# A change to a kernel

A Trainium2 kernel in Tile. Each change is traced through the code before it is run; then its result is given, and at the end why.

## The inputs

From the reference program:

~~~python
kernel_name = 'mk_gnn_ffn_d4_gnn_r16_cf23c2'
~~~

The reference program's inputs, by name, type and shape:

~~~text
x: float32 [625, 512]
src: int32 [10000]
dst: int32 [10000]
edge_weight: float32 [10000]
L0_gnn_W: float32 [512, 512]
L0_gnn_b: float32 [512]
L0_ffn_ln1_g: float32 [512]
L0_ffn_ln1_b: float32 [512]
L0_ffn_Wq: float32 [512, 512]
L0_ffn_bq: float32 [512]
L0_ffn_Wk: float32 [512, 512]
L0_ffn_bk: float32 [512]
L0_ffn_Wv: float32 [512, 512]
L0_ffn_bv: float32 [512]
L0_ffn_Wo: float32 [512, 512]
L0_ffn_bo: float32 [512]
L0_ffn_gate_W: float32 [512, 8]
L0_ffn_gate_b: float32 [8]
L0_ffn_W1: float32 [8, 512, 2048]
L0_ffn_b1: float32 [8, 2048]
L0_ffn_W2: float32 [8, 2048, 512]
L0_ffn_b2: float32 [8, 512]
L1_gnn_W: float32 [512, 512]
L1_gnn_b: float32 [512]
L1_ffn_ln_g: float32 [512]
L1_ffn_ln_b: float32 [512]
L1_ffn_wg_group: float32 [512, 4]
L1_ffn_wg_inner: float32 [4, 512, 8]
L1_ffn_W1: float32 [4, 8, 512, 128]
L1_ffn_b1: float32 [4, 8, 128]
L1_ffn_W2: float32 [4, 8, 128, 512]
L1_ffn_b2: float32 [4, 8, 512]
L1_ffn_gln_g: float32 [4, 512]
L1_ffn_gln_b: float32 [4, 512]
L2_gnn_gate_W: float32 [512, 4]
L2_gnn_gate_b: float32 [4]
L2_gnn_Wl: float32 [4, 2, 512, 512]
L2_gnn_bl: float32 [4, 2, 512]
L2_gnn_Wr: float32 [4, 2, 512, 512]
L2_ffn_W_ih: float32 [4, 2048, 512]
L2_ffn_W_hh: float32 [4, 2048, 512]
L2_ffn_b_ih: float32 [4, 2048]
L2_ffn_b_hh: float32 [4, 2048]
L2_ffn_W_sel: float32 [4, 1536]
L2_ffn_b_sel: float32 [4]
L3_gnn_W1: float32 [512, 1024]
L3_gnn_b1: float32 [1024]
L3_gnn_W2: float32 [1024, 512]
L3_gnn_b2: float32 [512]
L3_ffn_pos_w: float32 [512, 1, 3]
L3_ffn_pos_b: float32 [512]
L3_ffn_qkv_w: float32 [1536, 512]
L3_ffn_qkv_b: float32 [1536]
L3_ffn_wo_w: float32 [512, 512]
L3_ffn_wo_b: float32 [512]
~~~

## The kernel

This version passes the check below. Parts that the changes do not touch are left out, as marked.

~~~python
from contextlib import ExitStack
import concourse.bass as bass
import concourse.tile as tile
from concourse import mybir
from concourse.bass import ds
from concourse._compat import with_exitstack
F32 = mybir.dt.float32
F16 = mybir.dt.float16
BF16 = mybir.dt.bfloat16
I32 = mybir.dt.int32
U32 = mybir.dt.uint32
AF = mybir.ActivationFunctionType
ALU = mybir.AluOpType
AX = mybir.AxisListType
ET = mybir.EngineType
PSUM = bass.MemoryType.PSUM
DRAM = bass.MemoryType.DRAM
N, D, P, NT = 625, 512, 125, 5
KC = D // 128
HALVES = ((0, 313), (313, 312))
EDGES = 10000
EC = EDGES // P
EPS = 1e-5
NEG = -3.0e38
FAR = -1.0e30
HEADS = 8
STEPS = 25
BLOCKS = N // STEPS
class Ctx:
    def __init__(self, tc, ins, out, stack):
        self.tc, self.nc, self.ins, self.out = tc, tc.nc, ins, out
        nc = tc.nc
        pool = lambda name, bufs, **k: stack.enter_context(tc.tile_pool(name=name, bufs=bufs, **k))
        self.keep = pool("keep", 1)
        self.weights = pool("weights", 3)
        self.small = pool("small", 2)
        self.dram = pool("scratch", 1, space=DRAM)
        self.iota = self.keep.tile([128, N], F32, name="iota")
        nc.gpsimd.iota(self.iota, pattern=[[1, N]], base=0, channel_multiplier=0,
                       allow_small_or_imprecise_dtypes=True)
        part = self.keep.tile([128, 1], F32, name="part")
        nc.gpsimd.iota(part, pattern=[[0, 1]], base=0, channel_multiplier=1,
                       allow_small_or_imprecise_dtypes=True)
        self.ident = self.keep.tile([128, 128], F32, name="ident")
        nc.vector.tensor_scalar(self.ident, self.iota[:, :128], part, None, op0=ALU.is_equal)
        self.ones = self.keep.tile([128, 128], F32, name="ones")
        nc.vector.memset(self.ones, 1.0)
        self.x = self.keep.tile([P, NT, D], F32, name="x")
        nc.sync.dma_start(self.x, ins["x"].rearrange("(t p) d -> p t d", p=P))
        self.graph = {
            k: self.dram.tile([P, NT, N], F32, name=f"graph_{k}") for k in ("weighted", "mean", "sym")
        }
    def weight(self, src, a):
        t = self.weights.tile([128, 2048], F32, name="w")
        v = t.rearrange("p (a b) -> p a b", a=a)
        self.nc.sync.dma_start(v, src)
        return v
    def row_bcast(self, pool, src, n, name, bufs=None):
        t = pool.tile([128, n], F32, name=name, **({"bufs": bufs} if bufs else {}))
        self.nc.scalar.dma_start(t, bass.AP(tensor=src.tensor, offset=src.offset, ap=[[0, 128], [1, n]]))
        return t
    def columns(self, pool, ps, src, n, name):
        rows = self.small.tile([128, 128], F32, name="rows")
        self.nc.scalar.dma_start(rows[:n], src)
        return self.flip(pool, ps, rows, n, name)
    def flip(self, pool, ps, rows, n, name):
        pt = ps.tile([128, 512], F32, name="pt")
        self.nc.tensor.transpose(pt[:, :n], rows[:n], self.ident[:n, :n])
        t = pool.tile([128, n], F32, name=name)
        self.nc.vector.tensor_copy(t, pt[:, :n])
        return t
    def rsqrt(self, out, v, shape):
        nc = self.nc
        s = self.small.tile(shape, F32, name="rs_s", tag=f"rs_s{shape[-1]}")
        nc.scalar.activation(s, v, AF.Sqrt)
        nc.vector.reciprocal(out, s)
        nc.vector.tensor_mul(s, out, out)
        nc.vector.tensor_mul(s, s, v)
        nc.vector.tensor_scalar(s, s, -0.5, 1.5, op0=ALU.mult, op1=ALU.add)
        nc.vector.tensor_mul(out, out, s)
    def layernorm(self, dst, src, g=None, b=None):
        nc = self.nc
        st = self.small.tile([P, NT, 6], F32, name="ln_st")
        mv = self.small.tile([P, NT, 2], F32, name="ln_mv")
        for t in range(NT):
            nc.vector.bn_stats(st[:, t], src[:, t])
            nc.vector.bn_aggr(mv[:, t], st[:, t])
        v = self.small.tile([P, NT], F32, name="ln_v")
        nc.vector.tensor_scalar_add(v, mv[:, :, 1], EPS)
        r = self.small.tile([P, NT], F32, name="ln_r")
        self.rsqrt(r, v, [P, NT])
        for t in range(NT):
            nc.vector.tensor_scalar(dst[:, t], src[:, t], mv[:, t, 0:1], r[:, t:t + 1],
                                    op0=ALU.subtract, op1=ALU.mult)
            if g is not None:
                nc.gpsimd.tensor_mul(dst[:, t], dst[:, t], g[:P])
                nc.gpsimd.tensor_add(dst[:, t], dst[:, t], b[:P])
    def feature_major(self, ps, dst, src):
        nc = self.nc
        for t in range(NT):
            pt = ps.tile([128, 512], F32, name="pt")
            for k in range(KC):
                nc.tensor.transpose(pt[:, k * P:(k + 1) * P], src[:, t, k * 128:(k + 1) * 128],
                                    self.ident[:P, :P])
            self.copy(t, dst[:, :, t * P:(t + 1) * P], pt[:, :KC * P].rearrange("p (k n) -> p k n", k=KC))
    def copy(self, turn, dst, src):
        if turn % 2:
            self.nc.scalar.copy(dst, src)
        else:
            self.nc.vector.tensor_copy(dst, src)
    def top8(self, values, n, pool):
        nc = self.nc
        mx = pool.tile([P, n, 8], F32, name="top_v")
        at = pool.tile([P, n, 8], U32, name="top_i")
        for i in range(n):
            nc.vector.max(mx[:, i], values[:, i])
            nc.vector.max_index(at[:, i], mx[:, i], values[:, i])
        atf = pool.tile([P, n, 8], F32, name="top_f")
        nc.vector.tensor_copy(atf, at)
        return mx, atf
    def one_hot(self, out, atf, i, weight, n):
        nc = self.nc
        cols = self.iota[:P, None, :8].to_broadcast([P, n, 8])
        nc.vector.tensor_tensor(out, cols, atf[:, :, i:i + 1].to_broadcast([P, n, 8]), ALU.is_equal)
        nc.vector.tensor_tensor(out, out, weight.to_broadcast([P, n, 8]), ALU.mult)
    def load_graph(self, pool, kind):
        m = pool.tile([P, NT, N], F32, name=f"m_{kind}")
        self.nc.sync.dma_start(m, self.graph[kind])
        return m
    def aggregate(self, out, m, t, h, start=True, stop=True):
        for s in range(NT):
            self.nc.tensor.matmul(out, m[:, s, t * P:(t + 1) * P], h[:, s, :],
                                  start=start and s == 0, stop=stop and s == NT - 1)
    def aggregate_T(self, ps, dst, m, h):
        for f in range(KC):
            for i, (n0, w) in enumerate(HALVES):
                pa = ps.tile([128, 512], F32, name="pa")
                for s in range(NT):
                    self.nc.tensor.matmul(pa[:, :w], h[:, s, f * 128:(f + 1) * 128], m[:, s, n0:n0 + w],
                                          start=s == 0, stop=s == NT - 1)
                self.copy(i, dst[:, f, n0:n0 + w], pa[:, :w])
    def linear(self, out, xT, t, w, start=True, stop=True):
        k_n = w.shape[1]
        for k in range(k_n):
            self.nc.tensor.matmul(out, xT[:, k, t * P:(t + 1) * P], w[:, k, :],
                                  start=start and k == 0, stop=stop and k == k_n - 1)
    def linear_T(self, out, xT, n0, w, wt, c, start=True, stop=True):
        k_n = wt.shape[1]
        for k in range(k_n):
            self.nc.tensor.matmul(out, wt[:, k, c * 128:(c + 1) * 128], xT[:, k, n0:n0 + w],
                                  start=start and k == 0, stop=stop and k == k_n - 1)
    def attention(self, qT, kT, v, oT, scale, topk):
        nc, tc = self.nc, self.tc
        with ExitStack() as st:
            E = st.enter_context
            work = E(tc.tile_pool(name="att", bufs=2))
            stat = E(tc.tile_pool(name="att_stat", bufs=4))
            ps_s = E(tc.tile_pool(name="att_ps_s", bufs=2, space=PSUM))
            ps_t = E(tc.tile_pool(name="att_ps_t", bufs=1, space=PSUM))
            ps_o = E(tc.tile_pool(name="att_ps_o", bufs=2, space=PSUM))
            for h in range(HEADS):
                c, r = h // 2, (h % 2) * 64
                pT = work.tile([P, NT, N], F32, name="pT")
                for t in range(NT):
                    s = ps_s.tile([P, 1024], F32, name="s")
# ... lines 166 to 168 left out
                    m8 = stat.tile([P, 8], F32, name="m8")
                    nc.vector.max(m8, s[:, :N])
                    nm = stat.tile([P, 1], F32, name="nm")
                    nc.vector.tensor_scalar_mul(nm, m8[:, 0:1], -scale)
                    p = work.tile([P, N], F32, name="p")
                    tot = stat.tile([P, 1], F32, name="tot")
                    if topk:
                        nc.scalar.activation(p, s[:, :N], AF.Exp, bias=nm, scale=scale)
                        rest = work.tile([P, N], F32, name="rest")
                        nc.vector.match_replace(rest, m8, s[:, :N], NEG)
                        n8 = stat.tile([P, 8], F32, name="n8")
# ... lines 180 to 185 left out
                    rt = stat.tile([P, 1], F32, name="rt")
                    nc.vector.reciprocal(rt, tot)
                    nc.gpsimd.tensor_scalar(p, p, rt, None, op0=ALU.mult)
                    pt = ps_t.tile([P, 2, 512], F32, name="ptr")
# ... lines 190 to 195 left out
                for i, (n0, w) in enumerate(HALVES):
                    o = ps_o.tile([128, 512], F32, name="o")
# ... lines 198 to 201 left out
def graph_and_L0_gnn(C):
    nc, tc, I = C.nc, C.tc, C.ins
    W0, W1 = 512, N - 512
    with ExitStack() as st:
        E = st.enter_context
        pool = E(tc.tile_pool(name="g", bufs=1))
        hot = E(tc.tile_pool(name="g_hot", bufs=4))
        pse = E(tc.tile_pool(name="g_ps", bufs=1, space=PSUM))
        ps = E(tc.tile_pool(name="g_ps2", bufs=1, space=PSUM))
        src = pool.tile([P, 2, EC], I32, name="edge_i")
        nc.sync.dma_start(src[:, 0], I["src"].rearrange("(p c) -> p c", p=P))
        nc.sync.dma_start(src[:, 1], I["dst"].rearrange("(p c) -> p c", p=P))
        ew = pool.tile([P, EC], F32, name="edge_w")
        nc.sync.dma_start(ew, I["edge_weight"].rearrange("(p c) -> p c", p=P))
        ef = pool.tile([P, 2, EC], F32, name="edge_f")
        nc.vector.tensor_copy(ef, src)
        iota = pool.tile([P, N], F16, name="iota16")
        nc.vector.tensor_copy(iota, C.iota[:P])
        part = pool.tile([P, 3, EC], F32, name="part")
        short = pool.tile([P, EC], BF16, name="short")
# ... lines 222 to 226 left out
        count = pool.tile([P, NT, N], F32, name="count")
        weighted = pool.tile([P, NT, N], F32, name="weighted")
        def edge_pass(dst, columns, between):
            wide = [pse.tile([P, W0], F32, name=f"wide{t}") for t in range(NT)]
            rest = [pse.tile([P, 4, 128], F32, name=f"rest{i}") for i in range(2)]
            for c in range(EC):
                hs = hot.tile([P, N], BF16, name="hot_src")
# ... lines 234 to 246 left out
        def hot_dst(c, k=None):
            hd = hot.tile([P, N], BF16, name="hot_dst", tag=f"hot_dst{k}")
            if k is None:
                nc.vector.tensor_scalar(hd, iota, ef[:, 1, c:c + 1], None, op0=ALU.is_equal)
            else:
                nc.vector.tensor_scalar(hd, iota, ef[:, 1, c:c + 1], part[:, k, c:c + 1],
                                        op0=ALU.is_equal, op1=ALU.mult)
            return hd
        edge_pass(count, lambda c: [hot_dst(c)], [])
        T = lambda shape, name: pool.tile(shape, F32, name=name)
        dcol, scol, tcol = T([P, NT], "dcol"), T([P, NT], "scol"), T([P, NT], "tcol")
        drow, inv, trow, srow = (T([P, N], k) for k in ("drow", "inv", "trow", "srow"))
        m, sym, m0 = (T([P, NT, N], k) for k in ("m", "sym", "m0"))
        xn, h = T([P, NT, D], "xn"), T([P, NT, D], "h")
        xT = T([128, KC, N], "xT")
        w = C.weight(I["L0_gnn_WT"].rearrange("(k p) n -> p k n", p=128), KC)
        bias = C.row_bcast(pool, I["L0_gnn_b"], D, "bias")
        todo = []
        do = todo.append
        def degrees():
            nc.vector.reduce_sum(dcol, count, axis=AX.X)
            nc.vector.tensor_scalar_add(dcol, dcol, 1.0)
            C.rsqrt(scol, dcol, [P, NT])
        def targets(n0, w_):
            pr = ps.tile([128, 512], F32, name="pt")
            for s in range(NT):
                nc.tensor.matmul(pr[:P, :w_], C.ones[:P, :P], count[:, s, n0:n0 + w_],
                                 start=s == 0, stop=s == NT - 1)
            nc.vector.tensor_copy(drow[:, n0:n0 + w_], pr[:P, :w_])
        def mean_row():
            nc.vector.tensor_scalar_max(inv, drow, 1.0)
            nc.vector.reciprocal(inv, inv)
        def mean(t):
            nc.gpsimd.tensor_mul(m[:, t], count[:, t], inv)
            if t == NT - 1:
                nc.sync.dma_start(C.graph["mean"], m)
        def symmetric(m, t, sq, col, row):
            nc.vector.scalar_tensor_tensor(m[:, t], count[:, t], col[:, t:t + 1], row, op0=ALU.mult, op1=ALU.mult)
            diag = m[:, t, t * P:(t + 1) * P]
            nc.vector.scalar_tensor_tensor(diag, C.ident[:P, :P], sq[:, t:t + 1], diag, op0=ALU.mult, op1=ALU.add)
        ssq, tsq = T([P, NT], "ssq"), T([P, NT], "tsq")
        def source_row(t):
            if t == 0:
                nc.vector.tensor_mul(ssq, scol, scol)
            dg = C.small.tile([P, P], F32, name="junk")
            nc.vector.tensor_scalar(dg, C.ident[:P, :P], scol[:, t:t + 1], None, op0=ALU.mult)
            pr = ps.tile([128, 512], F32, name="pt")
            nc.tensor.matmul(pr[:P, :P], C.ones[:P, :P], dg, start=True, stop=True)
            nc.vector.tensor_copy(srow[:, t * P:(t + 1) * P], pr[:P, :P])
        def target_row():
            nc.vector.tensor_scalar_add(drow, drow, 1.0)
            C.rsqrt(trow, drow, [P, N])
        def target_col():
            for t in range(NT):
                junk = C.small.tile([P, P], F32, name="junk")
                nc.vector.scalar_tensor_tensor(junk, C.ident[:P, :P], 1.0, trow[:, t * P:(t + 1) * P],
                                               op0=ALU.mult, op1=ALU.mult, accum_out=tcol[:, t:t + 1])
            nc.vector.tensor_mul(tsq, tcol, tcol)
        def target_sym(t):
            symmetric(sym, t, tsq, tcol, trow)
            if t == NT - 1:
                nc.sync.dma_start(C.graph["sym"], sym)
        def turn(t):
            pt = ps.tile([128, 512], F32, name="pt")
            for k in range(KC):
                nc.tensor.transpose(pt[:, k * P:(k + 1) * P], xn[:, t, k * 128:(k + 1) * 128], C.ident[:P, :P])
            nc.scalar.copy(xT[:, :, t * P:(t + 1) * P], pt[:, :KC * P].rearrange("p (k n) -> p k n", k=KC))
        def hidden(t):
            ph = ps.tile([128, 512], F32, name="pt")
            C.linear(ph[:P], xT, t, w)
            nc.vector.tensor_add(h[:, t], ph[:P], bias[:P])
        def layer(t):
            po = ps.tile([128, 512], F32, name="pt")
            C.aggregate(po[:P], m0, t, h)
            nc.vector.scalar_tensor_tensor(C.x[:, t], po[:P], 0.0, C.x[:, t], op0=ALU.max, op1=ALU.add)
# ... lines 322 to 340 left out
def L0_ffn(C):
    nc, tc, I = C.nc, C.tc, C.ins
    E8, FF = 8, 2048
    W = lambda name: I["L0_ffn_" + name]
    with ExitStack() as st:
        E = st.enter_context
        pool = E(tc.tile_pool(name="a", bufs=1))
        xn = pool.tile([P, NT, D], F32, name="xn")
        C.layernorm(xn, C.x)
        t_tok = pool.tile([P, NT, D], F32, name="t_tok")
        with ExitStack() as st2:
            apool = st2.enter_context(tc.tile_pool(name="aa", bufs=1))
            oT = apool.tile([128, KC, N], F32, name="oT")
            qT = apool.tile([128, KC, N], F32, name="qT")
            kT = apool.tile([128, KC, N], F32, name="kT")
            v = apool.tile([P, NT, D], F32, name="v")
            with tc.tile_pool(name="a_ps", bufs=2, space=PSUM) as ps:
                xT = apool.tile([128, KC, N], F32, name="xT")
                C.feature_major(ps, xT, xn)
                for dst, w, b in ((qT, "Wq", "bq"), (kT, "Wk", "bk")):
                    wt = C.weight(W(w).rearrange("(k p) n -> p k n", p=128), KC)
                    col = C.columns(pool, ps, W(b).rearrange("(c p) -> c p", p=128), KC, "col_" + b)
                    for c in range(KC):
                        for n0, n in HALVES:
                            pq = ps.tile([128, 512], F32, name="pq")
# ... lines 366 to 370 left out
                for t in range(NT):
                    pv = ps.tile([P, D], F32, name="pv")
# ... lines 373 to 375 left out
            with tc.tile_pool(name="a_ps2", bufs=2, space=PSUM) as ps:
                wt = C.weight(W("Wo").rearrange("(k p) n -> p k n", p=128), KC)
                bo = C.row_bcast(pool, W("bo"), D, "bias", 2)
                for t in range(NT):
                    po = ps.tile([P, D], F32, name="po")
# ... lines 381 to 386 left out
        tT = pool.tile([128, KC, N], F32, name="tT")
        sel = pool.tile([P, NT, E8], F32, name="sel")
        out = pool.tile([P, NT, D], F32, name="xn")
        with tc.tile_pool(name="a_ps3", bufs=2, space=PSUM) as ps:
            C.feature_major(ps, tT, t_tok)
            gw = pool.tile([128, KC, E8], F32, name="gw")
            nc.scalar.dma_start(gw, W("gate_W").rearrange("(k p) e -> p k e", p=128))
            gb = C.row_bcast(pool, W("gate_b"), E8, "gb")
            pg = ps.tile([P, NT, E8], F32, name="pg")
            for t in range(NT):
                C.linear(pg[:, t], tT, t, gw)
            pr = pool.tile([P, NT, E8], F32, name="probs")
            nc.vector.tensor_tensor(pr, pg, gb[:P, None, :].to_broadcast([P, NT, E8]), ALU.add)
            mx = pool.tile([P, NT], F32, name="gmax")
            nc.vector.reduce_max(mx, pr, axis=AX.X)
            nc.vector.tensor_tensor(pr, pr, mx[:, :, None].to_broadcast([P, NT, E8]), ALU.subtract)
            nc.scalar.activation(pr, pr, AF.Exp)
            nc.vector.reduce_sum(mx, pr, axis=AX.X)
            nc.vector.reciprocal(mx, mx)
            nc.vector.tensor_tensor(pr, pr, mx[:, :, None].to_broadcast([P, NT, E8]), ALU.mult)
            tv, tf = C.top8(pr, NT, pool)
            C.one_hot(sel, tf, 0, tv[:, :, 0:1], NT)
            selT = pool.tile([E8, NT, P], F32, name="selT")
            b2 = pool.tile([E8, D], F32, name="b2")
            nc.scalar.dma_start(b2, W("b2"))
            for t in range(NT):
                pt = ps.tile([128, 512], F32, name="pt")
                nc.tensor.transpose(pt[:E8, :P], sel[:, t], C.ident[:P, :P])
                nc.vector.tensor_copy(selT[:, t], pt[:E8, :P])
                po = ps.tile([P, D], F32, name="po")
# ... lines 417 to 419 left out
        with ExitStack() as st2:
            E2 = st2.enter_context
            hid_pool = E2(tc.tile_pool(name="a_hid", bufs=3))
            ps_h = E2(tc.tile_pool(name="a_ps_h", bufs=3, space=PSUM))
            ps_o = E2(tc.tile_pool(name="a_ps_o", bufs=1, space=PSUM))
            for e in range(E8):
                acc = [ps_o.tile([P, D], F32, name=f"eo{t}") for t in range(NT)]
                for q in range(4):
                    w1 = C.weight(W("W1")[e, :, q * 512:(q + 1) * 512].rearrange("(k p) n -> p k n", p=128), KC)
                    w2 = C.weight(W("W2")[e, q * 512:(q + 1) * 512, :].rearrange("(k p) n -> p k n", p=128), KC)
                    for c in range(4):
                        f = q * 4 + c
                        hid = hid_pool.tile([128, N], F32, name="hid")
                        for n0, n in HALVES:
                            ph = ps_h.tile([128, 512], F32, name="ph")
                            C.linear_T(ph[:, :n], tT, n0, n, w1, c)
                            nc.scalar.activation(hid[:, n0:n0 + n], ph[:, :n], AF.Gelu_apprx_tanh,
                                                 bias=b1[:, e * 16 + f:e * 16 + f + 1])
                        for t in range(NT):
                            nc.tensor.matmul(acc[t], hid[:, t * P:(t + 1) * P], w2[:, c, :],
                                             start=f == 0, stop=f == 15)
                for t in range(NT):
                    nc.vector.scalar_tensor_tensor(out[:, t], acc[t], sel[:, t, e:e + 1], out[:, t],
                                                   op0=ALU.mult, op1=ALU.add)
        for t in range(NT):
            nc.vector.tensor_add(C.x[:, t], C.x[:, t], out[:, t])
def L1_gnn(C):
    nc, tc, I = C.nc, C.tc, C.ins
    with ExitStack() as st:
        E = st.enter_context
        pool = E(tc.tile_pool(name="b", bufs=1))
        ps = E(tc.tile_pool(name="b_ps", bufs=2, space=PSUM))
        m = C.load_graph(pool, "weighted")
        xn = pool.tile([P, NT, D], F32, name="xn")
        C.layernorm(xn, C.x)
        xT = pool.tile([128, KC, N], F32, name="xT")
        C.feature_major(ps, xT, xn)
        w = C.weight(I["L1_gnn_W"].rearrange("(k p) n -> p k n", p=128), KC)
        bias = C.row_bcast(pool, I["L1_gnn_b"], D, "bias")
        h = pool.tile([P, NT, D], F32, name="h")
        for t in range(NT):
            ph = ps.tile([P, D], F32, name="ph")
            C.linear(ph, xT, t, w)
            C.copy(t, h[:, t], ph)
        for t in range(NT):
            po = ps.tile([P, D], F32, name="ph")
            C.aggregate(po, m, t, h)
            y = pool.tile([P, D], F32, name="y", bufs=2)
            nc.vector.tensor_add(y, po, bias[:P])
            nc.vector.scalar_tensor_tensor(y, y, 0.0, xn[:, t], op0=ALU.max, op1=ALU.add)
            nc.gpsimd.tensor_add(C.x[:, t], C.x[:, t], y)
def L1_ffn(C):
    nc, tc, I = C.nc, C.tc, C.ins
    G, EX, NG = 4, 8, 5
    W = lambda name: I["L1_ffn_" + name]
    with ExitStack() as st:
        E = st.enter_context
        pool = E(tc.tile_pool(name="c", bufs=1))
        xin = pool.tile([P, NT, D], F32, name="xin")
        C.layernorm(xin, C.x)
        z = pool.tile([P, NT, D], F32, name="z")
        C.layernorm(z, xin, C.row_bcast(pool, W("ln_g"), D, "ln_g"), C.row_bcast(pool, W("ln_b"), D, "ln_b"))
        zT = pool.tile([128, KC, N], F32, name="zT")
        lg = pool.tile([P, NT, NG, EX], F32, name="lg")
        nc.vector.memset(lg, FAR)
        with tc.tile_pool(name="c_ps", bufs=2, space=PSUM) as ps:
            xT = pool.tile([128, KC, N], F32, name="xT")
            C.feature_major(ps, xT, xin)
            C.feature_major(ps, zT, z)
            wg = pool.tile([128, KC, G], F32, name="wg")
            nc.scalar.dma_start(wg, W("wg_group").rearrange("(k p) g -> p k g", p=128))
            wi = pool.tile([128, KC, G, EX], F32, name="wi")
            for g in range(G):
                nc.scalar.dma_start(wi[:, :, g], W("wg_inner")[g].rearrange("(k p) e -> p k e", p=128))
            for t in range(NT):
                pg = ps.tile([P, G], F32, name="pg")
                C.linear(pg, xT, t, wg)
                nc.vector.tensor_copy(lg[:, t, G, :G], pg)
                pi = ps.tile([P, G * EX], F32, name="pi")
# ... lines 499 to 502 left out
        tv, tf = C.top8(lg.rearrange("p t g e -> p (t g) e"), n, pool)
        s0 = pool.tile([P, n, 1], F32, name="s0")
        s1 = pool.tile([P, n, 1], F32, name="s1")
# ... lines 506 to 510 left out
        gate = pool.tile([P, n, EX], F32, name="gate")
        second = pool.tile([P, n, EX], F32, name="second")
# ... lines 513 to 515 left out
        out = pool.tile([P, NT, D], F32, name="xT")
        moe = pool.tile([P, NT, D], F32, name="moe")
        y = pool.tile([P, NT, D], F32, name="y")
        rows = E(tc.tile_pool(name="c_rows", bufs=2))
        hid_pool = E(tc.tile_pool(name="c_hid", bufs=3))
        ps_h = E(tc.tile_pool(name="c_ps_h", bufs=3, space=PSUM))
        ps_o = E(tc.tile_pool(name="c_ps_o", bufs=3, space=PSUM))
        ps_t = E(tc.tile_pool(name="c_ps_t", bufs=1, space=PSUM))
        for g in range(G):
            b2 = rows.tile([EX, D], F32, name="b2")
# ... lines 526 to 528 left out
            for t in range(NT):
                pt = ps_t.tile([EX, P], F32, name="ptg")
                nc.tensor.transpose(pt, gate[:, t * NG + g], C.ident[:P, :P])
                gT = rows.tile([EX, P], F32, name="gT")
                nc.vector.tensor_copy(gT, pt)
                po = ps_o.tile([P, D], F32, name="po")
                nc.tensor.matmul(po, gT, b2, start=True, stop=True)
                nc.vector.tensor_add(moe[:, t], po, z[:, t])
            for e4 in range(EX // 4):
                w1 = C.weights.tile([128, 4, KC, 128], F32, name="w")
# ... lines 539 to 541 left out
                for e in range(4):
                    ex = e4 * 4 + e
                    hid = hid_pool.tile([128, N], F32, name="hid")
                    for n0, w in HALVES:
                        ph = ps_h.tile([128, 512], F32, name="ph")
# ... lines 547 to 549 left out
                    for t in range(NT):
                        po = ps_o.tile([P, D], F32, name="po")
# ... lines 552 to 564 left out
def L2_gnn(C):
    nc, tc, I = C.nc, C.tc, C.ins
    EX = 4
    W = lambda name: I["L2_gnn_" + name]
    with ExitStack() as st:
        E = st.enter_context
        pool = E(tc.tile_pool(name="d", bufs=1))
        m = C.load_graph(pool, "mean")
        xn = pool.tile([P, NT, D], F32, name="xn")
        C.layernorm(xn, C.x)
        xT = pool.tile([128, KC, N], F32, name="xT")
        aT = pool.tile([128, KC, N], F32, name="aT")
        with tc.tile_pool(name="d_ps", bufs=2, space=PSUM) as ps:
            C.feature_major(ps, xT, xn)
            gw = pool.tile([128, KC, EX], F32, name="gw")
            nc.scalar.dma_start(gw, W("gate_W").rearrange("(k p) e -> p k e", p=128))
            gb = C.row_bcast(pool, W("gate_b"), EX, "gb")
            pg = ps.tile([P, NT, EX], F32, name="pg")
            for t in range(NT):
                C.linear(pg[:, t], xT, t, gw)
            pr = pool.tile([P, NT, 8], F32, name="probs")
            nc.vector.memset(pr, -1.0)
            p4 = pool.tile([P, NT, EX], F32, name="p4")
            nc.vector.tensor_tensor(p4, pg, gb[:P, None, :].to_broadcast([P, NT, EX]), ALU.add)
            mx = pool.tile([P, NT], F32, name="gmax")
# ... lines 590 to 596 left out
            gate = pool.tile([P, NT, 8], F32, name="gate")
            second = pool.tile([P, NT, 8], F32, name="second")
# ... lines 599 to 603 left out
        work = E(tc.tile_pool(name="d_work", bufs=2))
        ps_h = E(tc.tile_pool(name="d_ps_h", bufs=3, space=PSUM))
        ps_o = E(tc.tile_pool(name="d_ps_o", bufs=4, space=PSUM))
        for e in range(EX):
            wl, wr = (C.weight(W(n)[e, 0].rearrange("(k p) n -> p k n", p=128), KC) for n in ("Wl", "Wr"))
            hT = work.tile([128, KC, N], F32, name="hT")
            for c in range(KC):
                for n0, w in HALVES:
                    ph = ps_h.tile([128, 512], F32, name="ph")
# ... lines 613 to 618 left out
            hw = work.tile([P, NT, D], F32, name="hw")
            for t in range(NT):
                po = ps_o.tile([P, D], F32, name="po")
                C.linear(po, hT, t, wl)
                C.copy(t, hw[:, t], po)
            for t in range(NT):
                po = ps_o.tile([P, D], F32, name="po")
                C.linear(po, hT, t, wr, stop=False)
                C.aggregate(po, m, t, hw, start=False)
                y = work.tile([P, D], F32, name="y")
# ... lines 629 to 631 left out
def L2_ffn(C):
    nc, tc, I = C.nc, C.tc, C.ins
    S = 4
    W = lambda name: I["L2_ffn_" + name]
    ORDER = (1, 0, 3, 2)
    gx = C.dram.tile([BLOCKS, S, 4, 128, STEPS * 4], F32, name="gx")
    xs = C.dram.tile([1, N * 8 + 8], F32, name="xs")
    with ExitStack() as st:
        E = st.enter_context
        pool = E(tc.tile_pool(name="e", bufs=1))
        whh = pool.tile([128, S, KC, 4 * D], F32, name="whh")
# ... lines 643 to 648 left out
        wx = pool.tile([128, KC, 8], F32, name="wx")
        nc.scalar.dma_start(wx, W("WselT")[:, 8:12])
        wsel = pool.tile([128, 2, 4, 8], F32, name="wsel")
# ... lines 652 to 655 left out
        with ExitStack() as st2:
            E2 = st2.enter_context
            p2 = E2(tc.tile_pool(name="e_in", bufs=1))
            ps = E2(tc.tile_pool(name="e_ps", bufs=2, space=PSUM))
            xT = p2.tile([128, KC, N], F32, name="xT")
            xn = p2.tile([P, NT, D], F32, name="xn", tag="gates", bufs=2)
            C.layernorm(xn, C.x)
            C.feature_major(ps, xT, xn)
            b = p2.tile([16, 2, D], F32, name="b")
# ... lines 665 to 667 left out
            pt = ps.tile([128, 512], F32, name="pt")
            for s in range(4):
                nc.tensor.transpose(pt[:, s * 16:s * 16 + 16], b[:, 0, s::4], C.ident[:16, :16])
            bias = p2.tile([128, 64], F32, name="bias")
            nc.vector.tensor_copy(bias, pt[:, :64])
            sel = p2.tile([P, NT, 8], F32, name="sel")
            bsel = p2.tile([128, 8], F32, name="bsel")
# ... lines 675 to 677 left out
            for t in range(NT):
                pt = ps.tile([128, 512], F32, name="pt")
# ... lines 680 to 685 left out
            for e in range(S):
                for g, q in enumerate(ORDER):
                    w = C.weight(W("WihT")[e, :, q * 512:(q + 1) * 512].rearrange("(k p) n -> p k n", p=128), KC)
                    gt = p2.tile([128, N, 4], F32, name="gt", tag="gates", bufs=2)
                    for s in range(4):
                        for i, (n0, n) in enumerate(HALVES):
                            pg = ps.tile([128, 512], F32, name="pg", bufs=4)
# ... lines 693 to 703 left out
        with ExitStack() as st2:
            E2 = st2.enter_context
            state = E2(tc.tile_pool(name="e_state", bufs=1))
            hist = state.tile([128, N + 1, KC], F32, name="hist")
            with tc.tile_pool(name="e_ps2", bufs=1, space=PSUM) as ps:
                recurrence(C, state, ps, whh, wsel, gx, xs, hist)
            with tc.tile_pool(name="e_ps3", bufs=2, space=PSUM) as ps:
                for t in range(NT):
                    pt = ps.tile([P, D], F32, name="pt")
# ... lines 713 to 716 left out
def recurrence(C, pool, ps, whh, wsel, gx, xs, hist):
    nc, tc = C.nc, C.tc
    S = 4
    t_ = lambda shape, name, dtype=F32: pool.tile(shape, dtype, name=name)
# ... lines 721 to 732 left out
    mx, ix = t_([1, 8], "mx"), t_([1, 8], "ix", U32)
    pa = ps.tile([128, 384], F32, name="pa")
    po = ps.tile([128, 128], F32, name="po")
    lg = ps.tile([1, 8], F32, name="lg")
    spare = ps.tile([128, 512], F32, name="spare")
# ... lines 738 to 743 left out
    sem = {k: nc.alloc_semaphore(f"lstm_{k}") for k in names}
# ... lines 745 to 747 left out
    loaded = [nc.alloc_semaphore(f"lstm_dma{i}") for i in range(2)]
    free = [nc.alloc_semaphore(f"lstm_free{i}") for i in range(2)]
    with tc.tile_critical():
        with nc.Block() as block:
            @block.sync
            def _(sync):
                for b in range(BLOCKS):
                    if b >= 2:
                        sync.wait_ge(free[b % 2], b // 2)
                    sync.dma_start(gxb[b % 2].rearrange("p a u c -> p a (u c)"),
                                   gx[b].rearrange("s q p f -> p (s q) f")).then_inc(loaded[b % 2], 16)
                    sync.dma_start(xsb[b % 2], xs[0:1, b * STEPS * 8:(b + 1) * STEPS * 8 + 8]
                                   ).then_inc(loaded[b % 2], 16)
# ... lines 761 to 778 left out
                    def gates(e):
                        for out, c0, n, name in ((pa, 0, 384, "a"), (po, 384, 128, "o")):
                            for s in range(KC):
                                for j in range(4):
                                    m = pe.matmul(out[32 * j:32 * j + 1], hT[:, s:s + 1],
                                                  whh[:, e, s, j * 512 + c0:j * 512 + c0 + n],
                                                  start=s == 0, stop=s == KC - 1)
                                if name == "a" and s == 0:
                                    pe.sem_clear(every)
                                    pe.sem_inc(sem["st"])
                            m.then_inc(sem[name])
# ... lines 790 to 800 left out
            def _(act):
                for _ in range(N):
                    act.wait_ge(sem["ga"], 1)
                    act.activation(sfi, ga[:, 0:2], AF.Sigmoid).then_inc(sem["ga"], -1)
                    act.activation(cg[:, 1], ga[:, 2], AF.Tanh).then_inc(sem["fig"])
                    act.wait_ge(sem["ao"], 1)
                    act.activation(so, go, AF.Sigmoid).then_inc(sem["so"])
                    act.wait_ge(sem["c"], 1)
                    act.activation(th, cg[:, 0], AF.Tanh).then_inc(sem["th"])
# ... lines 810 to 822 left out
                        dve.max(mx, lg).then_inc(sem["mx"])
                        wait("mx")
                        dve.max_index(ix, mx, lg).then_inc(sem["ix"])
                        wait("st").then_inc(sem["st"], -1)
# ... lines 827 to 838 left out
                        dve.transpose(col_o, po.rearrange("p (r s) -> p s r", s=4)).then_inc(sem["to"])
                        wait("fig")
                        dve.tensor_tensor(prod, sfi, cg, ALU.mult).then_inc(sem["pr"])
# ... lines 842 to 857 left out
def L3_gnn(C):
    nc, tc, I = C.nc, C.tc, C.ins
    W = lambda name: I["L3_gnn_" + name]
    K2 = 8
    with ExitStack() as st:
        E = st.enter_context
        pool = E(tc.tile_pool(name="f", bufs=1))
        ps = E(tc.tile_pool(name="f_ps", bufs=2, space=PSUM))
        m = C.load_graph(pool, "sym")
        xn = pool.tile([P, NT, D], F32, name="xn")
        C.layernorm(xn, C.x)
        aT = pool.tile([128, KC, N], F32, name="aT")
        C.aggregate_T(ps, aT, m, xn)
        b1 = C.columns(pool, ps, W("b1").rearrange("(c p) -> c p", p=128), K2, "b1")
        b2 = C.row_bcast(pool, W("b2"), D, "b2")
        hT = pool.tile([128, K2, N], F32, name="hT")
        for j in range(2):
            w1 = C.weight(W("W1")[:, j * 512:(j + 1) * 512].rearrange("(k p) n -> p k n", p=128), KC)
            for c in range(4):
                for n0, w in HALVES:
                    ph = ps.tile([128, 512], F32, name="pa")
# ... lines 879 to 881 left out
        w2 = [C.weight(W("W2")[j * 512:(j + 1) * 512, :].rearrange("(k p) n -> p k n", p=128), KC) for j in range(2)]
        hw = pool.tile([P, NT, D], F32, name="hw")
        for t in range(NT):
            po = ps.tile([P, D], F32, name="po")
# ... lines 886 to 888 left out
        for t in range(NT):
            po = ps.tile([P, D], F32, name="po")
            C.aggregate(po, m, t, hw)
            y = pool.tile([P, D], F32, name="y", bufs=2)
            nc.vector.tensor_add(y, po, b2[:P])
            nc.vector.scalar_tensor_tensor(C.x[:, t], y, 0.0, C.x[:, t], op0=ALU.max, op1=ALU.add)
def L3_ffn(C):
    nc, tc, I = C.nc, C.tc, C.ins
    W = lambda name: I["L3_ffn_" + name]
    with ExitStack() as st:
        E = st.enter_context
        pool = E(tc.tile_pool(name="h", bufs=1))
        qT = pool.tile([128, KC, N], F32, name="qT")
        kT = pool.tile([128, KC, N], F32, name="kT")
        v = pool.tile([P, NT, D], F32, name="v")
        oT = pool.tile([128, KC, N], F32, name="oT")
        with tc.tile_pool(name="h_ps", bufs=2, space=PSUM) as ps:
            xn = pool.tile([P, NT, D], F32, name="xn")
            C.layernorm(xn, C.x)
            xT = pool.tile([128, KC, N], F32, name="xT")
            C.feature_major(ps, xT, xn)
            pw = pool.tile([128, KC, 3], F32, name="pw")
            nc.scalar.dma_start(pw, W("pos_w").rearrange("(k p) c -> p k c", p=128))
            pb = C.columns(pool, ps, W("pos_b").rearrange("(k p) -> k p", p=128), KC, "pb")
            yT = pool.tile([128, KC, N], F32, name="yT")
# ... lines 914 to 922 left out
            for j, dst in enumerate((qT, kT)):
                w = C.weight(W("qkv_wT")[:, j * 512:(j + 1) * 512].rearrange("(k p) n -> p k n", p=128), KC)
                for c in range(KC):
                    for n0, n in HALVES:
                        pq = ps.tile([128, 512], F32, name="pq")
# ... lines 928 to 932 left out
            for t in range(NT):
                pv = ps.tile([P, D], F32, name="pv")
# ... lines 935 to 937 left out
        with tc.tile_pool(name="h_ps2", bufs=2, space=PSUM) as ps:
            w = C.weight(W("wo_wT").rearrange("(k p) n -> p k n", p=128), KC)
            bo = C.row_bcast(pool, W("wo_b"), D, "bo")
            for t in range(NT):
                po = ps.tile([P, D], F32, name="po")
# ... lines 943 to 945 left out
PHASES = [graph_and_L0_gnn, L0_ffn, L1_gnn, L1_ffn, L2_gnn, L2_ffn, L3_gnn, L3_ffn]
@with_exitstack
def kernel_body(ctx: ExitStack, tc: tile.TileContext, ins, out: bass.AP):
    C = Ctx(tc, ins, out, ctx)
    for phase in PHASES:
        phase(C)
    rows = out.rearrange("(t p) d -> t p d", p=P)
    for t in range(NT):
        tc.nc.sync.dma_start(rows[t], C.x[:, t])
# ... lines 955 to 958 left out
    def gates(name):
        v = a.pop(name)
        v = v.reshape(4, 4, D, *v.shape[2:])
        return np.stack([v[:, 0], v[:, 1], v[:, 3], v[:, 2]], axis=1).reshape(4, 4 * D, *v.shape[3:])
# ... lines 963 to 974 left out
def kernel(**inputs):
# ... lines 976 to 978 left out
    arrays, ins = {}, {}
    for name, a in laid_out(inputs).items():
        arrays[f"in_{name}_dram"] = a
        ins[name] = nc.dram_tensor(f"in_{name}_dram", a.shape, mybir.dt.from_np(a.dtype), kind="ExternalInput").ap()
    out = nc.dram_tensor("out_0_dram", (N, D), F32, kind="ExternalOutput").ap()
# ... lines 984 to 988 left out
~~~

## The check

Each version is built for the chip and then run in the instruction-level simulator with its race detector on. The run must end, and the outputs must be finite and agree with the reference within bounds. A version can fail by a data race, a semaphore race, a deadlock, NaN or inf, wrong values, a read of memory that it has not written, or a refusal by the build. The simulator fills memory that was never written with NaN and refuses most reads of bytes that still belong to an earlier tile. Tile gives a tile its slot at its first write; tiles of one tag take their slots in the order in which the code first writes them, while other ready work may be reordered; a deadlock over slots is found when the kernel is built.

## Change 1, to the kernel above

~~~diff
--- before.py
+++ after.py
@@ -26,6 +26,8 @@
 HEADS = 8
 STEPS = 25
 BLOCKS = N // STEPS
+SLOTS = 64
+RING = 5
 class Ctx:
     def __init__(self, tc, ins, out, stack):
         self.tc, self.nc, self.ins, self.out = tc, tc.nc, ins, out
@@ -346,6 +348,17 @@
         E = st.enter_context
         pool = E(tc.tile_pool(name="a", bufs=1))
         xn = pool.tile([P, NT, D], F32, name="xn")
+        ring = E(tc.tile_pool(name="a_w", bufs=RING))
+        parts = [(e, q, n) for e in range(E8) for q in range(4) for n in ("W1", "W2")]
+        loaded = {}
+        def load(upto):
+            for key in parts[len(loaded):upto]:
+                e, q, n = key
+                src = W(n)[e, :, q * 512:(q + 1) * 512] if n == "W1" else W(n)[e, q * 512:(q + 1) * 512, :]
+                w = ring.tile([128, KC, 512], F32, name="ring")
+                nc.sync.dma_start(w, src.rearrange("(k p) n -> p k n", p=128))
+                loaded[key] = w
+        load(RING)
         C.layernorm(xn, C.x)
         t_tok = pool.tile([P, NT, D], F32, name="t_tok")
         with ExitStack() as st2:
@@ -386,26 +399,141 @@
                 C.layernorm(t_tok, xn, g, b)
         tT = pool.tile([128, KC, N], F32, name="tT")
         sel = pool.tile([P, NT, E8], F32, name="sel")
-        out = pool.tile([P, NT, D], F32, name="xn")
-        with tc.tile_pool(name="a_ps3", bufs=2, space=PSUM) as ps:
-            C.feature_major(ps, tT, t_tok)
-            gw = pool.tile([128, KC, E8], F32, name="gw")
-            nc.scalar.dma_start(gw, W("gate_W").rearrange("(k p) e -> p k e", p=128))
-            gb = C.row_bcast(pool, W("gate_b"), E8, "gb")
-            pg = ps.tile([P, NT, E8], F32, name="pg")
-            for t in range(NT):
-                C.linear(pg[:, t], tT, t, gw)
-            pr = pool.tile([P, NT, E8], F32, name="probs")
-            nc.vector.tensor_tensor(pr, pg, gb[:P, None, :].to_broadcast([P, NT, E8]), ALU.add)
-            mx = pool.tile([P, NT], F32, name="gmax")
-            nc.vector.reduce_max(mx, pr, axis=AX.X)
-            nc.vector.tensor_tensor(pr, pr, mx[:, :, None].to_broadcast([P, NT, E8]), ALU.subtract)
-            nc.scalar.activation(pr, pr, AF.Exp)
-            nc.vector.reduce_sum(mx, pr, axis=AX.X)
-            nc.vector.reciprocal(mx, mx)
-            nc.vector.tensor_tensor(pr, pr, mx[:, :, None].to_broadcast([P, NT, E8]), ALU.mult)
-            tv, tf = C.top8(pr, NT, pool)
-            C.one_hot(sel, tf, 0, tv[:, :, 0:1], NT)
+        late = pool.tile([P, NT], F32, name="late")
+        most = pool.tile([1, 1], I32, name="most")
+        with ExitStack() as st2:
+            E2 = st2.enter_context
+            rpool = E2(tc.tile_pool(name="a_r", bufs=1))
+            R = lambda shape, name: rpool.tile(shape, F32, name=name)
+            slots = R([P, E8 * SLOTS], "slots")
+            nc.gpsimd.iota(slots, pattern=[[1, E8 * SLOTS]], base=0, channel_multiplier=0,
+                           allow_small_or_imprecise_dtypes=True)
+            place = R([128, E8], "place")
+            nc.gpsimd.iota(place, pattern=[[SLOTS, E8]], base=0, channel_multiplier=1,
+                           allow_small_or_imprecise_dtypes=True)
+            before = R([P, P], "before")
+            nc.vector.tensor_scalar(before, C.iota[:P, :P], place[:P, 0:1], None, op0=ALU.is_gt)
+            G = R([P, NT, E8 * SLOTS], "G")
+            xg = R([128, KC, E8 * SLOTS], "xg")
+            srow = R([128, N], "srow")
+            slot, rk, gv = R([P, NT], "slot"), R([P, NT], "rk"), R([P, NT], "gv")
+            oh, rank, base = (R([P, NT, E8], k) for k in ("oh", "rank", "base"))
+            with tc.tile_pool(name="a_ps3", bufs=2, space=PSUM) as ps:
+                C.feature_major(ps, tT, t_tok)
+                gw = pool.tile([128, KC, E8], F32, name="gw")
+                nc.scalar.dma_start(gw, W("gate_W").rearrange("(k p) e -> p k e", p=128))
+                gb = C.row_bcast(pool, W("gate_b"), E8, "gb")
+                pg = ps.tile([P, NT, E8], F32, name="pg", bufs=1)
+                for t in range(NT):
+                    C.linear(pg[:, t], tT, t, gw)
+                pr = pool.tile([P, NT, E8], F32, name="probs")
+                nc.vector.tensor_tensor(pr, pg, gb[:P, None, :].to_broadcast([P, NT, E8]), ALU.add)
+                mx = pool.tile([P, NT], F32, name="gmax")
+                nc.vector.reduce_max(mx, pr, axis=AX.X)
+                nc.vector.tensor_tensor(pr, pr, mx[:, :, None].to_broadcast([P, NT, E8]), ALU.subtract)
+                nc.scalar.activation(pr, pr, AF.Exp)
+                nc.vector.reduce_sum(mx, pr, axis=AX.X)
+                nc.vector.reciprocal(mx, mx)
+                nc.vector.tensor_tensor(pr, pr, mx[:, :, None].to_broadcast([P, NT, E8]), ALU.mult)
+                tv, tf = C.top8(pr, NT, pool)
+                nc.vector.tensor_copy(gv, tv[:, :, 0])
+                cols = C.iota[:P, None, :E8].to_broadcast([P, NT, E8])
+                nc.vector.tensor_tensor(oh, cols, tf[:, :, 0:1].to_broadcast([P, NT, E8]), ALU.is_equal)
+                pn = ps.tile([P, 2, NT, E8], F32, name="pn", bufs=1)
+                nc.tensor.matmul(pn[:, 0], before, oh, start=True, stop=True)
+                nc.tensor.matmul(pn[:, 1], C.ones[:P, :P], oh, start=True, stop=True)
+                nc.vector.memset(base[:, 0], 0.0)
+                for t in range(1, NT):
+                    nc.vector.tensor_add(base[:, t], base[:, t - 1], pn[:, 1, t - 1])
+                nc.vector.tensor_add(rank, base, pn[:, 0])
+                nc.vector.tensor_mul(rank, rank, oh)
+                nc.vector.reduce_sum(rk, rank, axis=AX.X)
+                nc.vector.tensor_scalar(late, rk, float(SLOTS), None, op0=ALU.is_ge)
+                nc.vector.scalar_tensor_tensor(slot, tf[:, :, 0], float(SLOTS), rk, op0=ALU.mult, op1=ALU.add)
+                nc.vector.scalar_tensor_tensor(slot, late, float(2 * E8 * SLOTS), slot, op0=ALU.mult, op1=ALU.add)
+                top = pool.tile([1, 1], F32, name="top")
+                nc.vector.tensor_add(base[0:1, 0], base[0:1, NT - 1], pn[0:1, 1, NT - 1])
+                nc.vector.reduce_max(top, base[0:1, 0], axis=AX.X)
+                nc.vector.tensor_copy(most, top)
+                nc.vector.tensor_mul(mx, gv, late)
+                nc.vector.tensor_tensor(sel, oh, mx[:, :, None].to_broadcast([P, NT, E8]), ALU.mult)
+                for t in range(NT):
+                    nc.vector.tensor_scalar(G[:, t], slots, slot[:, t:t + 1], None, op0=ALU.is_equal)
+                for h in range(E8 * SLOTS // 512):
+                    for k in range(KC):
+                        pt = ps.tile([128, 512], F32, name="pt")
+                        for t in range(NT):
+                            nc.tensor.matmul(pt, t_tok[:, t, k * 128:(k + 1) * 128], G[:, t, h * 512:(h + 1) * 512],
+                                             start=t == 0, stop=t == NT - 1)
+                        C.copy(k, xg[:, k, h * 512:(h + 1) * 512], pt)
+                for t in range(NT):
+                    dg = C.small.tile([P, P], F32, name="junk")
+                    nc.vector.tensor_scalar(dg, C.ident[:P, :P], slot[:, t:t + 1], None, op0=ALU.mult)
+                    pt = ps.tile([128, 512], F32, name="pt")
+                    nc.tensor.matmul(pt[:, :P], C.ones[:P], dg, start=True, stop=True)
+                    nc.vector.tensor_copy(srow[:, t * P:(t + 1) * P], pt[:, :P])
+                b1 = C.columns(pool, ps, W("b1").rearrange("e (c p) -> (e c) p", p=128), 128, "b1")
+            work = E2(tc.tile_pool(name="a_work", bufs=2))
+            ps_h = E2(tc.tile_pool(name="a_ps_h", bufs=2, space=PSUM))
+            ps_y = E2(tc.tile_pool(name="a_ps_y", bufs=1, space=PSUM))
+            ps_o = E2(tc.tile_pool(name="a_ps_o", bufs=1, space=PSUM))
+            acc = [ps_o.tile([P, D], F32, name=f"eo{t}") for t in range(NT)]
+            state = {}
+            def first(e, q):
+                load(parts.index((e, q, "W1")) + 1 + RING)
+                w1 = loaded[e, q, "W1"]
+                ph = ps_h.tile([128, 4, SLOTS], F32, name="ph")
+                for c in range(4):
+                    for k in range(KC):
+                        nc.tensor.matmul(ph[:, c], w1[:, k, c * 128:(c + 1) * 128], xg[:, k, e * SLOTS:(e + 1) * SLOTS],
+                                         start=k == 0, stop=k == KC - 1)
+                hid = work.tile([128, 4, SLOTS], F32, name="hid")
+                for c in range(4):
+                    f = e * 16 + q * 4 + c
+                    nc.scalar.activation(hid[:, c], ph[:, c], AF.Gelu_apprx_tanh, bias=b1[:, f:f + 1])
+                state[e, q] = hid
+            def second(e, q):
+                load(parts.index((e, q, "W2")) + 1 + RING)
+                hid, w2 = state[e, q], loaded[e, q, "W2"]
+                if q == 0:
+                    state[e] = ps_y.tile([128, D], F32, name="y")
+                for c in range(4):
+                    nc.tensor.matmul(state[e][:SLOTS], hid[:, c], w2[:, c, :], start=q == 0 and c == 0,
+                                     stop=q == 3 and c == 3)
+                if q == 3:
+                    b2 = C.row_bcast(work, W("b2")[e], D, "b2")
+                    ys = work.tile([128, D], F32, name="ys")
+                    nc.vector.tensor_add(ys, state[e], b2)
+                    gt = work.tile([128, N], F32, name="gt")
+                    nc.vector.tensor_scalar(gt, srow, place[:, e:e + 1], None, op0=ALU.is_equal)
+                    state[e] = ys, gt
+            def scatter(e):
+                ys, gt = state[e]
+                for t in range(NT):
+                    nc.tensor.matmul(acc[t], gt[:, t * P:(t + 1) * P], ys, start=e == 0, stop=e == E8 - 1)
+            steps = [(e, q) for e in range(E8) for q in range(4)]
+            for i, (e, q) in enumerate(steps):
+                first(e, q)
+                if i:
+                    second(*steps[i - 1])
+                if q == 1 and e:
+                    scatter(e - 1)
+            second(*steps[-1])
+            scatter(E8 - 1)
+            for t in range(NT):
+                nc.vector.scalar_tensor_tensor(C.x[:, t], acc[t], gv[:, t:t + 1], C.x[:, t], op0=ALU.mult, op1=ALU.add)
+        count = nc.values_load(most, min_val=0, max_val=N, skip_runtime_bounds_check_because="a number of nodes")
+        with tc.If(count > SLOTS):
+            L0_late(C, pool, tT, sel)
+def L0_late(C, pool, tT, sel):
+    nc, tc = C.nc, C.tc
+    E8 = 8
+    W = lambda name: C.ins["L0_ffn_" + name]
+    with ExitStack() as st:
+        E = st.enter_context
+        pool = E(tc.tile_pool(name="al", bufs=1))
+        out = pool.tile([P, NT, D], F32, name="out")
+        with tc.tile_pool(name="al_ps", bufs=2, space=PSUM) as ps:
             selT = pool.tile([E8, NT, P], F32, name="selT")
             b2 = pool.tile([E8, D], F32, name="b2")
             nc.scalar.dma_start(b2, W("b2"))
@@ -417,30 +545,28 @@
                 nc.tensor.matmul(po, selT[:, t], b2, start=True, stop=True)
                 nc.vector.tensor_copy(out[:, t], po)
             b1 = C.columns(pool, ps, W("b1").rearrange("e (c p) -> (e c) p", p=128), 128, "b1")
-        with ExitStack() as st2:
-            E2 = st2.enter_context
-            hid_pool = E2(tc.tile_pool(name="a_hid", bufs=3))
-            ps_h = E2(tc.tile_pool(name="a_ps_h", bufs=3, space=PSUM))
-            ps_o = E2(tc.tile_pool(name="a_ps_o", bufs=1, space=PSUM))
-            for e in range(E8):
-                acc = [ps_o.tile([P, D], F32, name=f"eo{t}") for t in range(NT)]
-                for q in range(4):
-                    w1 = C.weight(W("W1")[e, :, q * 512:(q + 1) * 512].rearrange("(k p) n -> p k n", p=128), KC)
-                    w2 = C.weight(W("W2")[e, q * 512:(q + 1) * 512, :].rearrange("(k p) n -> p k n", p=128), KC)
-                    for c in range(4):
-                        f = q * 4 + c
-                        hid = hid_pool.tile([128, N], F32, name="hid")
-                        for n0, n in HALVES:
-                            ph = ps_h.tile([128, 512], F32, name="ph")
-                            C.linear_T(ph[:, :n], tT, n0, n, w1, c)
-                            nc.scalar.activation(hid[:, n0:n0 + n], ph[:, :n], AF.Gelu_apprx_tanh,
-                                                 bias=b1[:, e * 16 + f:e * 16 + f + 1])
-                        for t in range(NT):
-                            nc.tensor.matmul(acc[t], hid[:, t * P:(t + 1) * P], w2[:, c, :],
-                                             start=f == 0, stop=f == 15)
-                for t in range(NT):
-                    nc.vector.scalar_tensor_tensor(out[:, t], acc[t], sel[:, t, e:e + 1], out[:, t],
-                                                   op0=ALU.mult, op1=ALU.add)
+        hid_pool = E(tc.tile_pool(name="al_hid", bufs=2))
+        ps_h = E(tc.tile_pool(name="al_ps_h", bufs=3, space=PSUM))
+        ps_o = E(tc.tile_pool(name="al_ps_o", bufs=1, space=PSUM))
+        for e in range(E8):
+            acc = [ps_o.tile([P, D], F32, name=f"eo{t}") for t in range(NT)]
+            for q in range(4):
+                w1 = C.weight(W("W1")[e, :, q * 512:(q + 1) * 512].rearrange("(k p) n -> p k n", p=128), KC)
+                w2 = C.weight(W("W2")[e, q * 512:(q + 1) * 512, :].rearrange("(k p) n -> p k n", p=128), KC)
+                for c in range(4):
+                    f = q * 4 + c
+                    hid = hid_pool.tile([128, N], F32, name="hid")
+                    for n0, n in HALVES:
+                        ph = ps_h.tile([128, 512], F32, name="ph")
+                        C.linear_T(ph[:, :n], tT, n0, n, w1, c)
+                        nc.scalar.activation(hid[:, n0:n0 + n], ph[:, :n], AF.Gelu_apprx_tanh,
+                                             bias=b1[:, e * 16 + f:e * 16 + f + 1])
+                    for t in range(NT):
+                        nc.tensor.matmul(acc[t], hid[:, t * P:(t + 1) * P], w2[:, c, :],
+                                         start=f == 0, stop=f == 15)
+            for t in range(NT):
+                nc.vector.scalar_tensor_tensor(out[:, t], acc[t], sel[:, t, e:e + 1], out[:, t],
+                                               op0=ALU.mult, op1=ALU.add)
         for t in range(NT):
             nc.vector.tensor_add(C.x[:, t], C.x[:, t], out[:, t])
 def L1_gnn(C):
~~~

### Trace

1. The diff in order.
 - Constants `SLOTS = 64`, `RING = 5`.
 - L0_ffn start: pool `a_w`, tag `ring`, 5 slots of `[128, 4, 512]` F32 (8192 bytes each); `load` issues sync DMAs.
 - The old `out` in pool `a` goes; `late [125,5]` and `most [1,1]` I32 come.
 - Pool `a_r`: `slots`, `place`, `before`, `G`, `xg`, `srow`, `slot`, `rk`, `gv`, `oh`, `rank`, `base`.
 - PSUM `a_ps3`: tag `pt` twice, `pg` once, new `pn` once.
 - Routing arithmetic, gather matmuls into `xg`, and `srow` by diagonal matmuls.
 - Expert loop: `a_work` (2 each of `hid`, `b2`, `ys`, `gt`), PSUM `ph` x2, `y` x1, `eo0`..`eo4`.
 - `first`, `second`, `scatter`; the result is added into `C.x`.
 - `values_load` and `tc.If(count > SLOTS)` around `L0_late`, the old dense code under pools `al*`.

2. Does the ring deadlock? `load(RING)` writes parts 0..4. `first(0,0)` calls `load(0+1+5)`, so part 5 needs part 0's slot, and part 0's readers are that same call's matmuls, which need only part 0 and `xg`. `first(0,1)` calls `load(8)`: parts 6 and 7 take the slots of parts 1 and 2. Part 1 is read in `second(0,0)`, part 2 in `first(0,1)`; both are already loaded. Middle trip `first(4,0)`: index 32, loading up to 38; parts 36 and 37 take the slots of parts 31 and 32, and part 32 is the part being read. At the end the slice stops at 64. No consumer needs a load behind its own release, so no cycle.

3. Do the attention-time allocations still fit with 40960 more bytes? `keep` 13824, `weights` 24576, `small` about 7.7 thousand, `aa` about 50.3 thousand, and `att` up to about 35.9 thousand if `topk` is set. The `topk` value at the call, and further `pool` tiles, are in left-out lines of L0_ffn, so the total cannot be formed exactly. It may lie close to the 208 KiB usable per partition, which leaves some risk of a build refusal. In the expert phase `aa` and `att` are gone; `a_r` is about 24 thousand bytes and `a_work` about 15 thousand, which fits easily.

4. PSUM banks. `a_ps3`: 2 + 1 + 1 = 4. Expert phase: `ph` 2 + `y` 1 + `eo` 5 = 8, exactly all of them. Late: `al_ps` 4, closed before 3 + 5 = 8. These fit.

5. Routing operands. `before[p, j]` is 1 where `j > p`; as the stationary operand it gives, at output m, the count of earlier tokens k < m. `base[:, t]` adds the totals of tile t-1. `rank` has one PSUM input, `pn`. `late` tests rank ≥ 64, and `slot` is then pushed up by 1024, beyond 511, so no slot matches. `base[0:1, 0]` is overwritten only after `rank` reads it in code order, and Tile tracks that dependency. Top-1 values and `sel` for late tokens agree with the dense fallback. The GpSimd iotas write SBUF only. This part closes.

6. Accumulation bits in shared banks. `ph[:, c]` runs four groups one after another; each starts after the previous has finished, so the whole-bank clearing of bits that the Trainium skill's PSUM page states harms no open group. `pn[:, 0]` and `pn[:, 1]` are single matmuls. `state[e]` has one start, at q=0, c=0. The five `acc` tiles have their own banks and stay open from e=0 to e=7 without another start. Closed.

7. Gather shapes. `xg` takes `pt` of 128 rows by 512 columns from `t_tok` 125x128 and `G` 125x512, for four values of k and one h. All 512 slots are written; empty ones get zero. `srow` gets all 128 partitions, since `C.ones[:P]` has 128 columns, and five pieces of 125 columns cover 625.

8. The second layer. `state[e] = ps_y.tile([128, D], ...)` has 128 partitions. Who writes them? Only `nc.tensor.matmul(state[e][:SLOTS], hid[:, c], w2[:, c, :], ...)`: `hid[:, c]` is `[128, 64]`, so the output is partitions 0..63. Nothing writes partitions 64..127 of this tile. At q == 3 the code does `nc.vector.tensor_add(ys, state[e], b2)`, with no slice, on all 128 partitions and 512 columns.

9. Could something close that? No memset of `state[e]` exists in the printed code, and these lines are all shown. The bank was reached by earlier pools of L0_ffn or graph_and_L0_gnn, whose tiles are finished; upper-half bytes would thus be either never written or those of an earlier tile. The check refuses the latter, and fills the former with NaN. Matmul into quadrants 0 and 1 leaves quadrants 2 and 3 untouched on the data side. It is met at e=0, in `second(0, 3)`.

10. Would the upper half be harmless if read? `place[:, e]` is 64e + p for p in 0..127, so `gt` rows 64..127 are one for tokens whose slot is 64(e+1)..64(e+1)+63, the next expert's tokens. `scatter(e)` contracts over all 128 rows: `acc[t]` would receive upper `ys` rows for those tokens. Even with finite leftovers this gives wrong values for experts 1..7, and NaN rows would spread through zero times NaN.

11. Remaining places. `hid` has two slots: `first(0,2)` takes the slot of (0,0), released in `second(0,0)`. `y` with one slot: `second(1,0)` waits for the add of e=0. `ys` and `gt` of e-1 are read at q == 1 of e, and for e=7 after the loop; two slots suffice. `most` is written from `top` before `values_load`. The final `C.x` update has one PSUM input. `L0_late` defines its own `b1`, `b2`, `out`. No other fault is found.

12. Weighing. The read of `state[e]` rows 64..127 is certain on every schedule and comes before the wrong scatter of step 10 can act. The space question of step 3 is only possible. The forecast is a refused or uninitialised read of PSUM in the first expert's `tensor_add`; NaN, then wrong values, are the follow-on effects.

Verdict before the run: it reads memory that it has not written, or goes out of bounds (chance of passing: 3 in 100).

### Result

The version read memory that it had not written, or went out of bounds.

~~~text
RuntimeError: Attempt to read data for psum tensor y_6104 (id: 190) accessed memory that's potentially conflicting with
  - pq_4735 (line 378, id: 58)
  - s_5722 (line 167, id: 157)
  - pg_5906 (line 426, id: 171)
~~~

## Trying a fix

Steps 8 and 9 found this fault: `y_6104` (id 190) is `state[e]`, and the tiles listed, `pq_4735`, `s_5722` and `pg_5906`, are earlier PSUM tiles. Step 10 shows why the contraction in `scatter` must also stop at row `SLOTS`.

~~~diff
--- before.py
+++ after.py
@@ -504,5 +504,5 @@
                     b2 = C.row_bcast(work, W("b2")[e], D, "b2")
                     ys = work.tile([128, D], F32, name="ys")
-                    nc.vector.tensor_add(ys, state[e], b2)
+                    nc.vector.tensor_add(ys[:SLOTS], state[e][:SLOTS], b2[:SLOTS])
                     gt = work.tile([128, N], F32, name="gt")
                     nc.vector.tensor_scalar(gt, srow, place[:, e:e + 1], None, op0=ALU.is_equal)
@@ -511,5 +511,5 @@
                 ys, gt = state[e]
                 for t in range(NT):
-                    nc.tensor.matmul(acc[t], gt[:, t * P:(t + 1) * P], ys, start=e == 0, stop=e == E8 - 1)
+                    nc.tensor.matmul(acc[t], gt[:SLOTS, t * P:(t + 1) * P], ys[:SLOTS], start=e == 0, stop=e == E8 - 1)
             steps = [(e, q) for e in range(E8) for q in range(4)]
             for i, (e, q) in enumerate(steps):
~~~

The add now reads only the 64 partitions that the matmuls write, and `scatter` contracts over those rows, which match exactly the slots 64e to 64e+63. No tile changes size or count. The remaining risk is a second fault hidden behind this stop, in the later experts, the register load or the `tc.If` block; the routing arithmetic recounts correctly, so a pass is likely. Chance of passing: 88 in 100.

The patched version passed the check.

The run confirms that the 64-row add and contraction pass the check; the patched version was not run on a chip. The patch cures the fault and gives up nothing. The two hunks ran only together. The cause's "must also stop at row `SLOTS`" is too strong: zeroed upper rows of `ys` would also add nothing to `acc`. The result does not say that `L0_late` ran, but the count does: 625 tokens over 8 experts put at least 79, more than `SLOTS`, on one of them.

## Why change 1 failed

The deciding rule, that a read of bytes still belonging to an earlier tile is refused, comes from the check. Before the change each `acc[t]` had `P` rows and a matmul with `P` stationary columns wrote them all, so the whole-tile read was covered.

A chip would be harmed too (not run). The Trainium skill's PSUM page says that bytes a matmul does not write keep their old data. For e = 0..6 those leftovers plus `b2` of expert e would be added into `acc` for the next expert's tokens.

The trace in hindsight. The forecast was right. Steps 8, 9 and 10 decided it, and they hold: the 64-row output beside the 128-row `tensor_add`, the search for another writer, and the use of the upper rows in `scatter`. Step 3 left the SBUF total open because of left-out lines in L0_ffn and the unseen `topk` argument. The runs settle that doubt: the failure was no lack of space, and the patched version, with the same allocations, passes. Step 9 also left open whose bytes lay there; the message answers that.

To carry over. When a change shrinks a matmul's output to fewer partitions than its PSUM tile has, compare the partition range of each later read with the rows written, and follow it into any matmul that contracts over those rows.
